# A change to a kernel

A Trainium2 kernel in Tile. Each change is traced through the code before it is run; then its result is given, and at the end why.

## The inputs

The reference program's inputs, by name, type and shape:

~~~text
L0_attn_x: float32 [4, 512, 512]
L0_attn_Wq: float32 [512, 512]
L0_attn_bq: float32 [512]
L0_attn_Wk: float32 [512, 512]
L0_attn_bk: float32 [512]
L0_attn_Wv: float32 [512, 512]
L0_attn_bv: float32 [512]
L0_attn_Wo: float32 [512, 512]
L0_attn_bo: float32 [512]
L0_ffn_gate_cp: float32 [8134]
L0_ffn_up_cp: float32 [8134]
L0_ffn_down_cp: float32 [8134]
~~~

## The kernel

This version passes the check below.

~~~python
import math
from collections import deque
from contextlib import ExitStack
import numpy as np
import concourse.bass as bass
import concourse.tile as tile
from concourse import mybir
from concourse.masks import make_identity
from concourse._compat import with_exitstack
F32 = mybir.dt.float32
I32 = mybir.dt.int32
AF = mybir.ActivationFunctionType
ALU = mybir.AluOpType
PSUM = bass.MemoryType.PSUM
P = 128
B, S, D, H = 4, 512, 512, 16
HD = D // H
INTER = 2048
EPS = 1e-5
NB = D // P
NTT = B * NB
NG = 4
NHG = H // NG
NEG = -3.0e38
LAG = 3
BIG = 3.4e38
SLOPES = [2.0 ** (-8.0 / H * (h + 1)) for h in range(H)]
NSAMP = INTER * D
NCTRL = max(16, int(NSAMP / 128.9))
GRID = np.linspace(0.0, NCTRL - 1.0, NSAMP, dtype=np.float64)
SEG = np.clip(np.floor(GRID).astype(np.int64), 0, NCTRL - 2)
NCG = 8
NCD = 20
NRT = INTER // P
Q32 = 32
ND = 64
NI = 4
NW, NW4 = 11, 4
NST = NW4 + 1
LINKS = [(0, 0), (2, 1), (1, 0), (2, 2), (1, 1), (3, 2), (4, 3), (3, 3)]
def control_parts(rows, cols, nc):
    seg = SEG.reshape(rows, cols)
    f = GRID.reshape(rows, cols) - seg
    f2, f3 = f * f, f * f * f
    h = (
        0.5 * (-f + 2.0 * f2 - f3),
        0.5 * (2.0 - 5.0 * f2 + 3.0 * f3),
        0.5 * (f + 4.0 * f2 - 3.0 * f3),
        0.5 * (f3 - f2),
    )
    rel = seg - seg[:, :1]
    assert rel.min() >= 0 and rel.max() + 4 <= nc
    phi = np.zeros((rows, nc, cols))
    rr, cc = np.meshgrid(np.arange(rows), np.arange(cols), indexing="ij")
    for k in range(4):
        phi[rr, rel + k, cc] = h[k]
    points = np.clip(seg[:, :1] - 1 + np.arange(nc)[None, :], 0, NCTRL - 1)
    return phi, rel, points
def first_knots(rows, cols):
    start = GRID.reshape(rows, cols)[:, 0]
    return (np.floor(start) + 1.0 - start) / (GRID[1] - GRID[0])
def pieces(rel, knot, rows):
    late = (np.ptp(knot[rows]) > 64.0) & (knot[rows] < 64.0)
    return rel[rows] - late[:, None]
def mixed(piece):
    return np.nonzero(piece.max(axis=0) != piece.min(axis=0))[0]
def cubics(samples):
    s = np.asarray(samples, np.float64)
    half = max(0.5 * np.ptp(s), 1.0)
    v = np.vander((s - s.mean()) / half, min(4, len(s)), increasing=True)
    return np.linalg.qr(v)[0]
def runs(samples):
    s = np.sort(np.asarray(samples, np.int64))
    return np.split(s, np.nonzero(np.diff(s) != 1)[0] + 1) if len(s) else []
def matched(options, room):
    owner = {}
    def place(i, seen):
        for slot in ((r, k) for r in options[i] for k in range(room[r])):
            if slot not in seen:
                seen.add(slot)
                if slot not in owner or place(owner[slot], seen):
                    owner[slot] = i
                    return True
        return False
    for i in range(len(options)):
        place(i, set())
    got = np.full(len(options), -1)
    for (r, _), i in owner.items():
        got[i] = r
    return got
def down_groups(rel):
    knot = first_knots(D, INTER)
    order = np.argsort(knot, kind="stable")
    for shift in range(D):
        groups = np.roll(order, -shift).reshape(NB, P)
        quarter = np.full(INTER, -1)
        for r in range(NB):
            m = mixed(pieces(rel, knot, groups[r]))
            if (quarter[m] >= 0).any():
                break
            quarter[m] = r
        room = [INTER // NB - int((quarter == r).sum()) for r in range(NB)]
        free = np.nonzero(quarter < 0)[0]
        if len(free) != sum(room) or min(room) < 0:
            continue
        beside = [set(quarter[max(s - 1, 0) : s + 2].tolist()) - {-1} for s in free]
        got = matched([sorted(o) for o in beside], room)
        alone = free[got < 0]
        lack = [r for r in range(NB) if (got == r).sum() < room[r]]
        if len(alone) == NI and len(lack) == 1:
            quarter[free] = np.where(got < 0, lack[0], got)
            parts = [runs(np.setdiff1d(np.nonzero(quarter == r)[0], alone)) for r in range(NB)]
            if all(4 * len(p) <= ND for p in parts):
                return groups, quarter, alone
    raise AssertionError("no such groups")
def row_order(quarter):
    knot = first_knots(INTER, D)
    order = np.zeros((NRT, NB, Q32), np.int64)
    for r in range(NB):
        i = np.nonzero(quarter == r)[0]
        order[:, r] = i[np.argsort(knot[i], kind="stable")].reshape(NRT, Q32)
    return np.sort(order, axis=2).reshape(NRT, P)
def window(g, w):
    return min(max(8 * g + 129 * w - 1, 0), D - NW)
def row_tables(order):
    phi, rel, points = control_parts(INTER, D, NCG)
    knot = first_knots(INTER, D)
    piece = [pieces(rel, knot, order[g]) for g in range(NRT)]
    coef = np.zeros((NRT, P, NCG, 2 * Q32))
    stretch = np.zeros((P, len(LINKS), NRT * 4))
    for g in range(NRT):
        mix = mixed(piece[g])
        mine = phi[order[g]]
        at = {}
        for w in range(NW4):
            for e in range(NW):
                at[window(g, w) + e] = w // 2 * Q32 + w % 2 * NW + e
        assert all(s in at for s in mix)
        for s in mix:
            coef[g, :, :, at[s]] = mine[:, :, s]
        for r in runs(np.setdiff1d(np.arange(D), mix)):
            assert not np.diff(piece[g][0, r]).any()
            n = sum(window(g, w) + NW // 2 < r[0] for w in range(NW4))
            basis = cubics(r)
            whole = np.zeros((D, 4))
            whole[r, : basis.shape[1]] = basis
            for k in range(basis.shape[1]):
                part, row = divmod(k * NST + n, 2 * NST)
                coef[g, :, :, part * Q32 + 2 * NW + row] = mine[:, :, r] @ basis[:, k]
            for x, (s, q) in enumerate(LINKS):
                if s == n:
                    stretch[:, x, 4 * g : 4 * g + 4] = whole[q * P : (q + 1) * P]
                    whole[q * P : (q + 1) * P] = 0.0
            assert not whole.any()
    return coef, stretch, points[order]
def down_tables(groups, quarter, alone, order):
    phi, rel, points = control_parts(D, INTER, NCD)
    knot = first_knots(D, INTER)
    tile_of = np.zeros(INTER, np.int64)
    row_of = np.zeros(INTER, np.int64)
    for g in range(NRT):
        tile_of[order[g]] = g
        row_of[order[g]] = np.arange(P)
    basis = np.zeros((P, NRT, ND))
    moments = np.zeros((D, NCD, NB, ND))
    single_parts = np.zeros((D, NI, NCD))
    for r in range(NB):
        o = 0
        for run in runs(np.setdiff1d(np.nonzero(quarter == r)[0], alone)):
            c = cubics(run)
            for other in range(NB):
                if other != r:
                    g = groups[other]
                    assert not np.diff(pieces(rel, knot, g)[:, run], axis=1).any()
                    moments[g, :, r, o : o + c.shape[1]] = phi[g][:, :, run] @ c
            basis[row_of[run], tile_of[run], o : o + c.shape[1]] = c
            o += c.shape[1]
        assert o <= ND
    for r in range(NB):
        if r != quarter[alone[0]]:
            single_parts[groups[r]] = phi[groups[r]][:, :, alone].transpose(0, 2, 1)
    parts, ranges = [], []
    for c in range(NCD):
        values = np.stack(
            [
                phi[groups[r], c][:, order[:, r * Q32 : (r + 1) * Q32].reshape(-1)]
                for r in range(NB)
            ]
        ).reshape(NB, P, NRT, Q32)
        mom = moments[groups.reshape(-1), c].reshape(NB, P, NB, ND)
        both = []
        for a in (values, mom):
            hit = np.nonzero(a.any(axis=(0, 1, 2)))[0]
            lo, hi = int(hit[0]), int(hit[-1]) + 1
            both.append((lo, hi))
            parts.append(a[:, :, :, lo:hi].reshape(NB, P, -1))
        ranges.append(both)
    singles = single_parts[groups].transpose(1, 0, 2, 3)
    at = [(int(tile_of[s]), int(row_of[s])) for s in alone]
    return basis, np.concatenate(parts, axis=2), ranges, points[groups], singles, at
def query_scales():
    s = np.zeros((P, NHG), np.float32)
    for h in range(H):
        s[(h % NG) * HD : (h % NG + 1) * HD, h // NG] = 1.0 / math.sqrt(HD) / SLOPES[h]
    return s
def single(a):
    return np.ascontiguousarray(a.astype(np.float32))
GROUPS, _quarter, _alone = down_groups(control_parts(D, INTER, NCD)[1])
APART = int(_quarter[_alone[0]])
HORDER = GROUPS.reshape(-1)
ORDER = row_order(_quarter)
_coef, _stretch, ROW_POINTS = row_tables(ORDER)
_basis, _down, DOWN_RANGES, DOWN_POINTS, _singles, ALONE = down_tables(
    GROUPS, _quarter, _alone, ORDER
)
COEF = single(_coef.transpose(2, 1, 0, 3))
STRETCH, BASIS, DOWN = single(_stretch), single(_basis), single(_down)
SINGLES = single(_singles)
QSCALE = query_scales()
def moment_rows(k, r):
    if k == 0:
        pair = 2 - r // 2 * 2
        return [(pair, 0), (pair + 1, ND)]
    if r == APART:
        return [(r ^ 1, (r ^ 1) % 2 * ND)]
    return [(r ^ 1, 0), (-1, ND)]
def in_order(tc):
    last = {}
    for ins in list(tc.nc.cur_bb.bb.instructions):
        if ins.engine == mybir.EngineType.SP:
            continue
        if ins.engine in last:
            tc.add_manual_dep(
                ins,
                last[ins.engine],
                mybir.DependencyInfo(mybir.DependencyClass.NoSync, mybir.DependencyReason.DATA),
                reason="in order",
            )
        last[ins.engine] = ins.name
@with_exitstack
def block_kernel(
    ctx: ExitStack,
    tc: tile.TileContext,
    xT: bass.AP,
    cols: bass.AP,
    Wo: bass.AP,
    xp: bass.AP,
    Wqp: bass.AP,
    Wkp: bass.AP,
    Wvp: bass.AP,
    rowpts: bass.AP,
    downpts: bass.AP,
    coef: bass.AP,
    stretch: bass.AP,
    basis: bass.AP,
    singles: bass.AP,
    downtab: bass.AP,
    out: bass.AP,
):
    nc = tc.nc
    xpf = xp.rearrange("b s d -> (b s) d")
    keep = ctx.enter_context(tc.tile_pool(name="keep", bufs=1))
    dram = ctx.enter_context(tc.tile_pool(name="dram", bufs=1, space=bass.MemoryType.DRAM))
    mid = [dram.tile([P, S], F32, name=f"mid{j}") for j in range(NTT)]
    xnT = {}
    samples = [dram.tile([D + Q32, S], F32, name=f"samples{b}") for b in range(B)]
    moments = [dram.tile([NRT * 4 * NST, S], F32, name=f"moments{b}") for b in range(B)]
    feat = {0: keep.tile([P, 2, NB, S], F32, name="feat")}
    wT = keep.tile([P, NB, 4, P], F32, name="wT")
    dR = keep.tile([P, NRT, P], F32, name="dR")
    dM = keep.tile([P, 2, NB, P], F32, name="dM")
    basist = keep.tile([P, NRT, ND], F32, name="basist")
    gpt = keep.tile([P, 2, NRT, NCG], F32, name="gpt")
    dpt = keep.tile([P, NB, NCD], F32, name="dpt")
    stretcht = keep.tile([P, len(LINKS), NRT * 4], F32, name="stretcht")
    ident = keep.tile([P, P], F32, name="ident")
    make_identity(nc, ident)
    wp = ctx.enter_context(tc.tile_pool(name="woset", bufs=1))
    xpp = ctx.enter_context(tc.tile_pool(name="xp", bufs=1))
    ctp = ctx.enter_context(tc.tile_pool(name="ctxT", bufs=1))
    xtp = ctx.enter_context(tc.tile_pool(name="xt", bufs=3))
    wsb = {}
    def load_w(name, w, pool):
        wsb[name] = pool.tile([P, NB, D], F32, name=f"w{name}")
        nc.sync.dma_start(out=wsb[name], in_=w.rearrange("(c p) d -> p c d", p=P))
    bcol = wp.tile([P, 5, NHG], F32, name="bcol")
    bocol, qs = bcol[:, 3], bcol[:, 4]
    bqs = wp.tile([P, NHG], F32, name="bqs")
    dist = wp.tile([P, S], F32, name="dist")
    NC = NRT * Q32 + NB * ND
    wd = wp.tile([P, NB, NC], F32, name="wd")
    ctxT = {}
    def proj(b, r, pool, tag):
        xt = []
        def load():
            xt.append(xtp.tile([P, S], F32, name="xt"))
            nc.sync.dma_start(out=xt[0], in_=xT[b, r * P : (r + 1) * P, :])
        def go():
            ps = pool.tile([P, S], F32, name=tag)
            for c in range(NB):
                nc.tensor.matmul(
                    ps,
                    lhsT=wsb["o"][:, c, r * P : (r + 1) * P],
                    rhs=ctxT[b][:, c, :],
                    start=(c == 0),
                    stop=(c == NB - 1),
                )
            nc.vector.scalar_tensor_tensor(
                xt[0], ps, bocol[:, r : r + 1], xt[0], ALU.add, ALU.add
            )
            nc.sync.dma_start(out=mid[b * NB + r], in_=xt[0])
        return [load, go]
    def keep_samples(b):
        nc.sync.dma_start(out=samples[b][:D].rearrange("(c p) s -> p c s", p=P), in_=xnT[b])
    def stretch_moments(b):
        banks = [ps_m.tile([P, S], F32, name="mm") for _ in range(3)]
        place = {0: (0, 0), 2: (0, 1), 1: (1, 0), 3: (1, 1), 4: (2, 0)}
        seen = set()
        for x, (s, q) in enumerate(LINKS):
            k, half = place[s]
            nc.tensor.matmul(
                banks[k][half * 64 : (half + 1) * 64, :],
                lhsT=stretcht[:, x, :],
                rhs=xnT[b][:, q, :],
                start=(s not in seen),
                stop=(s in seen or s in (0, NST - 1)),
            )
            seen.add(s)
        rows = moments[b].rearrange("(m s) d -> s m d", s=NST)
        for k, ps in enumerate(banks):
            n = 64 if k == 2 else P
            o = xtp.tile([P, S], F32, name="out", bufs=2)
            if k == 1:
                nc.scalar.copy(o[:n], ps[:n])
            else:
                nc.vector.tensor_copy(o[:n], ps[:n])
            for s, (at, half) in place.items():
                if at == k:
                    nc.sync.dma_start(out=rows[s], in_=o[half * 64 : (half + 1) * 64])
    def load_feat(b):
        for j in range(NB):
            for w in range(NW4):
                to = feat[b][j * Q32 + w % 2 * NW : j * Q32 + (w % 2 + 1) * NW, w // 2]
                at = [window(NB * q + j, w) for q in range(NB)]
                lo, hi = 0, NB
                if at[1] - at[0] != Q32:
                    lo = 1
                if at[3] - at[2] != Q32:
                    hi = NB - 1
                for q in [*range(lo), *range(hi, NB)]:
                    nc.sync.dma_start(out=to[:, q], in_=samples[b][at[q] : at[q] + NW])
                rows = samples[b][at[lo] : at[lo] + (hi - lo) * Q32]
                nc.sync.dma_start(
                    out=to[:, lo:hi], in_=rows.rearrange("(q r) d -> r q d", r=Q32)[:NW]
                )
            rows = moments[b].rearrange("(q r) d -> r q d", q=NB)
            for part in range(2):
                nc.sync.dma_start(
                    out=feat[b][j * Q32 + 2 * NW : (j + 1) * Q32, part],
                    in_=rows[(2 * j + part) * 2 * NST : (2 * j + part + 1) * 2 * NST],
                )
    with ExitStack() as att:
        spl = att.enter_context(tc.tile_pool(name="spl", bufs=2))
        attw = att.enter_context(tc.tile_pool(name="attw", bufs=1))
        qkp = att.enter_context(tc.tile_pool(name="qk", bufs=2))
        vp = att.enter_context(tc.tile_pool(name="v", bufs=2))
        sp = att.enter_context(tc.tile_pool(name="soft", bufs=1))
        tp = att.enter_context(tc.tile_pool(name="turn", bufs=1))
        stat = att.enter_context(tc.tile_pool(name="stat", bufs=4))
        ps_s = att.enter_context(tc.tile_pool(name="ps_s", bufs=NG, space=PSUM))
        ps_c = att.enter_context(tc.tile_pool(name="ps_c", bufs=1, space=PSUM))
        ps_m = att.enter_context(tc.tile_pool(name="ps_m", bufs=3, space=PSUM))
        xpt = {}
        def load_x(b):
            xpt[b] = xpp.tile([P, NB, D], F32, name="xp")
            for t in range(NB):
                r = (b * NB + t) * P
                nc.sync.dma_start(out=xpt[b][:, t], in_=xpf[r : r + P, :])
        singlet = attw.tile([P, NB, NI, NCD], F32, name="singlet")
        wsingle = attw.tile([P, NB, NI], F32, name="wsingle")
        load_x(0)
        load_w("v", Wvp, attw)
        nc.sync.dma_start(out=bcol, in_=cols)
        load_w("q", Wqp, attw)
        load_w("k", Wkp, attw)
        nc.sync.dma_start(out=gpt, in_=rowpts)
        nc.sync.dma_start(out=dpt, in_=downpts)
        nc.sync.dma_start(out=stretcht, in_=stretch)
        nc.sync.dma_start(out=basist, in_=basis)
        nc.sync.dma_start(out=singlet, in_=singles)
        nc.gpsimd.iota(
            dist,
            pattern=[[1, S]],
            base=1 - S,
            channel_multiplier=0,
            allow_small_or_imprecise_dtypes=True,
        )
        nc.gpsimd.affine_select(
            out=dist[:, S - P :],
            in_=dist[:, S - P :],
            pattern=[[-1, P]],
            compare_op=ALU.is_ge,
            fill=NEG,
            base=0,
            channel_multiplier=1,
        )
        def row_weight_steps():
            w2 = dR.rearrange("p (w a) (t x) -> p w (a t) x", w=2, x=2 * Q32)
            room = wd.rearrange("p r n -> p (r n)")
            size = NRT * 2 * Q32
            spare = [
                feat[0].rearrange("p h c s -> p (h c s)")[:, k * size : (k + 1) * size]
                for k in range(3)
            ]
            temps = [room[:, :size], room[:, size : 2 * size]]
            shaped = lambda a: a.rearrange("p (t x) -> p t x", x=2 * Q32)
            tabs = {}
            def load(c):
                def go():
                    tabs[c] = shaped(spare[c % 3])
                    nc.sync.dma_start(out=tabs[c], in_=coef[c])
                return go
            def term(c, w):
                tmp = w2[:, w] if c == 0 else shaped(temps[w])
                def times():
                    g = gpt[:, w, :, c : c + 1].to_broadcast([P, NRT, 2 * Q32])
                    nc.vector.tensor_tensor(tmp, tabs[c], g, ALU.mult)
                def plus():
                    nc.vector.tensor_tensor(w2[:, w], w2[:, w], tmp, ALU.add)
                return [times, plus] if c else [times]
            def turn_rows(q):
                def go():
                    ps = ps_m.tile([P, 4, P], F32, name="mm")
                    for w in range(2):
                        for part in range(2):
                            for k in range(NB):
                                nc.tensor.matmul(
                                    ps[k * Q32 : (k + 1) * Q32, 2 * w + part, :],
                                    lhsT=w2[:, w, NB * q + k, part * Q32 : (part + 1) * Q32],
                                    rhs=ident,
                                    start=True,
                                    stop=True,
                                )
                    nc.scalar.copy(wT[:, q], ps)
                return go
            steps = [(0.0, load(0)), (0.0, load(1))]
            for c in range(NCG):
                if c + 2 < NCG:
                    steps.append((0.0, load(c + 2)))
                for w in range(2):
                    steps += [(1.2, half) for half in term(c, w)]
            return steps, [(1.0, turn_rows(q)) for q in range(NB)]
        sizes = [(NRT * (y[1] - y[0]), NB * (m[1] - m[0])) for y, m in DOWN_RANGES]
        offsets = np.cumsum([0] + [v + m for v, m in sizes])
        PER = 2
        widest = int(max(offsets[c + PER] - offsets[c] for c in range(0, NCD, PER)))
        def down_steps():
            tabs = {}
            def clear():
                nc.gpsimd.memset(wd, 0.0)
            def load(r, c):
                def go():
                    lo, hi = int(offsets[c]), int(offsets[c + PER])
                    tabs[r, c] = spl.tile([P, widest], F32, name="tab")
                    nc.sync.dma_start(out=tabs[r, c][:, : hi - lo], in_=downtab[r, :, lo:hi])
                return go
            def term(r, c):
                def go():
                    tab = tabs[r, c - c % PER]
                    at = int(offsets[c] - offsets[c - c % PER])
                    for part, n in enumerate(sizes[c]):
                        lo, hi = DOWN_RANGES[c][part]
                        cut = slice(0, NRT * Q32) if part == 0 else slice(NRT * Q32, NC)
                        groups = NRT if part == 0 else NB
                        w = wd[:, r, cut].rearrange("p (t x) -> p t x", t=groups)[:, :, lo:hi]
                        nc.vector.scalar_tensor_tensor(
                            w,
                            tab[:, at : at + n].rearrange("p (t x) -> p t x", t=groups),
                            dpt[:, r, c : c + 1],
                            w,
                            ALU.mult,
                            ALU.add,
                        )
                        at += n
                return go
            def turn_values(q):
                def go():
                    ps = ps_m.tile([P, NB, P], F32, name="mm")
                    for k in range(NB):
                        g = NB * q + k
                        for r in range(NB):
                            nc.tensor.matmul(
                                ps[r * Q32 : (r + 1) * Q32, k, :],
                                lhsT=wd[:, r, g * Q32 : (g + 1) * Q32],
                                rhs=ident,
                                start=True,
                                stop=True,
                            )
                    nc.scalar.copy(dR[:, NB * q : NB * (q + 1)], ps)
                return go
            def single_terms():
                cp = dpt.rearrange("p r (o c) -> p r o c", o=1).to_broadcast([P, NB, NI, NCD])
                nc.vector.tensor_tensor(singlet, singlet, cp, ALU.mult)
                nc.vector.tensor_reduce(
                    wsingle, singlet, axis=mybir.AxisListType.X, op=ALU.add
                )
            def turn_moments(k):
                def go():
                    ps = ps_m.tile([P, NB, P], F32, name="mm")
                    for r in range(NB):
                        m = wd[:, r, NRT * Q32 :].rearrange("p (t x) -> p t x", x=ND)
                        for src, lo in moment_rows(k, r):
                            w = wsingle[:, r, :] if src < 0 else m[:, src, :]
                            nc.tensor.matmul(
                                ps[lo : lo + w.shape[1], r, :],
                                lhsT=w,
                                rhs=ident,
                                start=True,
                                stop=True,
                            )
                    for r in range(NB):
                        for src, lo in moment_rows(k, r):
                            rows = slice(lo, lo + (NI if src < 0 else ND))
                            nc.scalar.copy(dM[rows, k, r], ps[rows, r])
                return go
            loads = [(r, c) for r in range(NB) for c in range(0, NCD, PER)]
            steps = [(0.0, clear), (0.0, load(*loads[0])), (0.0, load(*loads[1]))]
            for n, (r, c0) in enumerate(loads):
                steps += [(0.7, term(r, c)) for c in range(c0, c0 + PER)]
                if n + 2 < len(loads):
                    steps.append((0.0, load(*loads[n + 2])))
            steps.append((0.8, single_terms))
            steps += [(1.0, turn_values(q)) for q in range(NB)]
            return steps + [(1.0, turn_moments(k)) for k in range(2)]
        mean = wp.tile([P, NTT, 2], F32, name="mean")
        rstd = wp.tile([P, NTT], F32, name="rstd")
        variance, ready = {}, {}
        def stat_steps(b):
            r = rstd[:, b * NB : (b + 1) * NB]
            def moments_of(t):
                st = stat.tile([P, 6], F32, name="st")
                nc.vector.bn_stats(st, xpt[b][:, t])
                nc.vector.bn_aggr(mean[:, b * NB + t], st)
            def guess():
                variance[b] = var = stat.tile([P, NB], F32, name="var")
                nc.vector.tensor_scalar_add(var, mean[:, b * NB : (b + 1) * NB, 1], EPS)
                nc.vector.tensor_scalar(
                    r.bitcast(I32), var.bitcast(I32), -0.5, float(0x5F3759DF), ALU.mult, ALU.add
                )
            def better():
                nw = stat.tile([P, NB], F32, name="nw")
                nc.vector.tensor_tensor(nw, r, r, ALU.mult)
                nc.vector.tensor_tensor(nw, nw, variance[b], ALU.mult)
                nc.vector.tensor_scalar(nw, nw, -0.5, 1.5, ALU.mult, ALU.add)
                nc.vector.tensor_tensor(r, r, nw, ALU.mult)
            return [lambda t=t: moments_of(t) for t in range(NB)] + [guess] + 4 * [better]
        def first_stats(t0):
            r = rstd[:, t0 : t0 + 2]
            def moments_of(t):
                st = stat.tile([P, 6], F32, name="st")
                nc.vector.bn_stats(st, xpt[0][:, t])
                nc.vector.bn_aggr(mean[:, t], st)
            def root():
                variance[t0] = var = stat.tile([P, NB], F32, name="var")[:, :2]
                nc.vector.tensor_scalar_add(var, mean[:, t0 : t0 + 2, 1], EPS)
                nc.scalar.activation(r, var, AF.Sqrt)
            def better():
                inv = stat.tile([P, NB], F32, name="inv")[:, :2]
                nc.vector.reciprocal(inv, r)
                nw = stat.tile([P, NB], F32, name="nw")[:, :2]
                nc.vector.tensor_tensor(nw, inv, inv, ALU.mult)
                nc.vector.tensor_tensor(nw, nw, variance[t0], ALU.mult)
                nc.vector.tensor_scalar(nw, nw, -0.5, 1.5, ALU.mult, ALU.add)
                nc.vector.tensor_tensor(r, inv, nw, ALU.mult)
            return lambda: moments_of(t0), lambda: moments_of(t0 + 1), root, better
        def norm(b, t):
            def go():
                j = b * NB + t
                xn = tp.tile([P, D], F32, name="xn", bufs=2)
                ready[b, t] = xn
                nc.vector.tensor_scalar(
                    xn,
                    xpt[b][:, t],
                    mean[:, j, 0:1],
                    rstd[:, j : j + 1],
                    ALU.subtract,
                    ALU.mult,
                )
            def turn_it():
                xn = ready.pop((b, t))
                if t == 0:
                    xnT[b] = xtp.tile([P, NB, S], F32, name="xnT", bufs=2)
                ps = ps_m.tile([P, NB, P], F32, name="mm")
                for cb in range(NB):
                    nc.tensor.transpose(ps[:, cb, :], xn[:, cb * P : (cb + 1) * P], ident)
                nc.scalar.copy(xnT[b][:, :, t * P : (t + 1) * P], ps)
            return go, turn_it
        qk, vals = {}, {}
        def project(name, b, hg):
            def go():
                ps = ps_m.tile([P, S], F32, name="mm")
                for c in range(NB):
                    nc.tensor.matmul(
                        ps,
                        lhsT=wsb[name][:, c, hg * P : (hg + 1) * P],
                        rhs=xnT[b][:, c, :],
                        start=(c == 0),
                        stop=(c == NB - 1),
                    )
                o = qkp.tile([P, S], F32, name=f"{name}T")
                g = slice(hg, hg + 1)
                if name == "q":
                    nc.scalar.activation(o, ps, AF.Identity, bias=bqs[:, g], scale=qs[:, g])
                else:
                    nc.scalar.activation(o, ps, AF.Identity, bias=bcol[:, 1, g])
                qk[b, hg, name] = o
            return go
        def value(b, t):
            def go():
                if t == 0:
                    vals[b] = vp.tile([P, NB, D], F32, name="v")
                ps = ps_m.tile([P, D], F32, name="mm")
                for c in range(NB):
                    nc.tensor.matmul(
                        ps,
                        lhsT=xnT[b][:, c, t * P : (t + 1) * P],
                        rhs=wsb["v"][:, c, :],
                        start=(c == 0),
                        stop=(c == NB - 1),
                    )
                nc.vector.tensor_copy(vals[b][:, t, :], ps)
            return go
        units = [(b, hg, i) for b in range(B) for hg in range(NHG) for i in range(NB)]
        soft, pT, banks = {}, {}, {}
        def scores(u):
            b, hg, i = u
            nk = (i + 1) * P
            if i != 1:
                banks[b, hg] = [ps_s.tile([P, S], F32, name="s") for _ in range(NG)]
                for k, at in ((0, 0), (1, P)) if i == 0 else ((i, 0),):
                    for j in range(NG):
                        rows = slice(j * HD, (j + 1) * HD)
                        nc.tensor.matmul(
                            banks[b, hg][j][:, at : at + (k + 1) * P],
                            lhsT=qk[b, hg, "q"][rows, k * P : (k + 1) * P],
                            rhs=qk[b, hg, "k"][rows, : (k + 1) * P],
                            start=True,
                            stop=True,
                        )
            at = P if i == 1 else 0
            ps = [bank[:, at : at + nk] for bank in banks[b, hg]]
            p = sp.tile([P, NG, nk], F32, name=f"p{i}")
            low = stat.tile([P, NG], F32, name="low")
            total = stat.tile([P, NG], F32, name="sum")
            for j in range(NG):
                nc.vector.tensor_tensor_reduce(
                    out=p[:, j, :nk],
                    in0=ps[j],
                    in1=dist[:, S - nk :],
                    scale=-SLOPES[hg * NG + j],
                    scalar=BIG,
                    op0=ALU.add,
                    op1=ALU.min,
                    accum_out=low[:, j : j + 1],
                )
            soft[u] = p, low, total
        def exponentials(u, heads):
            p, low, total = soft[u]
            nk = (u[2] + 1) * P
            for j in heads:
                nc.scalar.activation(
                    p[:, j, :nk],
                    p[:, j, :nk],
                    AF.Exp,
                    bias=low[:, j : j + 1],
                    scale=-1.0,
                    accum_out=total[:, j : j + 1],
                )
        def normalize(u):
            p, _, total = soft[u]
            nk = (u[2] + 1) * P
            inv = stat.tile([P, NG], F32, name="inv")
            nc.vector.reciprocal(inv, total)
            for j in range(NG):
                nc.gpsimd.tensor_scalar(
                    p[:, j, :nk], p[:, j, :nk], inv[:, j : j + 1], 1.0, ALU.mult, ALU.mult
                )
        def turn(u, c):
            b, hg, i = u
            if i == c:
                pT[b, hg, c] = tp.tile([P, NG, (NB - c) * P], F32, name=f"pT{c}")
            p = soft[u][0]
            ps = ps_m.tile([P, NG, P], F32, name="mm")
            for j in range(NG):
                nc.tensor.transpose(ps[:, j, :], p[:, j, c * P : (c + 1) * P], ident)
            out = pT[b, hg, c][:, :, (i - c) * P : (i - c + 1) * P]
            if c % 2:
                nc.vector.tensor_copy(out, ps)
            else:
                nc.scalar.copy(out, ps)
        def values(b, hg):
            ps = ps_c.tile([P, S], F32, name="c")
            for c in range(NB):
                w = pT.pop((b, hg, c))
                for j in range(NG):
                    nc.tensor.matmul(
                        ps[j * HD : (j + 1) * HD, c * P :],
                        lhsT=vals[b][:, c, hg * P + j * HD : hg * P + (j + 1) * HD],
                        rhs=w[:, j, :],
                        start=(c == 0),
                        stop=(c == NB - 1),
                    )
            if hg == 0:
                if b == B - 1:
                    room = wd.rearrange("p r n -> p (r n)")[:, : NB * S]
                    ctxT[b] = room.rearrange("p (c s) -> p c s", c=NB)
                else:
                    ctxT[b] = ctp.tile([P, NB, S], F32, name="ctxT")
            def keep_it():
                nc.scalar.activation(
                    ctxT[b][:, hg], ps, AF.Identity, bias=bcol[:, 2, hg : hg + 1]
                )
            return keep_it
        items = {n: [] for n in range(len(units) + LAG)}
        small = {n: [] for n in range(len(units) + LAG)}
        early = {n: [] for n in range(len(units) + LAG)}
        def project_out(b, spots):
            for r, n in enumerate(spots):
                load, go = proj(b, r, ps_m, "mm")
                items[n - 2].append(load)
                (early if n % NB == NB - 1 else items)[n].append(go)
        for b in range(B):
            at = 4 * NHG * b
            for hg in range(NHG):
                nb, nh = divmod(b * NHG + hg + 1, NHG)
                if nb < B:
                    items[at + 4 * hg - (b > 0 and hg == 1)].append(project("q", nb, nh))
                    items[at + 4 * hg + 1].append(project("k", nb, nh))
            if b == 0:
                items[0].pop()
                items[0], items[1] = items[1], []
                for n, t in ((1, 1), (2, 2), (3, 3)):
                    items[n].append(value(0, t))
            elif b < B - 1:
                project_out(b - 1, [at + n for n in (4, 5, 6, 7)])
            else:
                project_out(b - 1, [at + n for n in (4, 6, 13, 14)])
            if b + 1 < B:
                for t in range(NB):
                    go, turn_it = norm(b + 1, t)
                    small[at + 7 + t].append(go)
                    items[at + 8 + t].append(turn_it)
                for n, t in ((10, 0), (11, 1), (14, 2), (15, 3)):
                    items[at + n].append(value(b + 1, t))
                for n, step in zip((1, 2, 3, 4, 5, 5, 6, 6, 7), stat_steps(b + 1)):
                    small[at + n].append(step)
                if b + 2 < B:
                    items[at + 11].append(lambda b=b: load_x(b + 2))
        for b in range(B):
            at = 4 * NHG * b
            items[max(at - 4, 0)].append(lambda b=b: keep_samples(b))
            items[[9, 18, 34, 50][b]].append(lambda b=b: stretch_moments(b))
        items[52].append(lambda: load_feat(0))
        (row_terms, row_turns), down = row_weight_steps(), down_steps()
        weights = deque(row_terms + down[:3] + row_turns + down[3:])
        warm = ps_m.tile([P, NB, P], F32, name="mm")
        for k in range(16):
            nc.tensor.matmul(warm[:, k % NB, :], lhsT=ident, rhs=ident, start=True, stop=True)
        one, two = first_stats(0), first_stats(2)
        for step in (*one[:3], two[0], one[3]):
            step()
        norms = [norm(0, t) for t in range(NB)]
        norms[0][0]()
        norms[1][0]()
        norms[0][1]()
        for step in two[1:]:
            step()
        norms[1][1]()
        norms[2][0]()
        norms[3][0]()
        value(0, 0)()
        nc.vector.tensor_tensor(bqs, bcol[:, 0], qs, ALU.mult)
        norms[2][1]()
        norms[3][1]()
        project("q", 0, 0)()
        project("k", 0, 0)()
        project("q", 0, 1)()
        load_x(1)
        load_w("o", Wo, wp)
        def some_weights(us):
            while weights and us > 0.0:
                cost, step = weights.popleft()
                step()
                us -= cost
        for n in range(len(units) + LAG):
            u = units[n] if n < len(units) else None
            old = units[n - LAG] if n >= LAG else None
            if 0 <= n - 1 < len(units):
                normalize(units[n - 1])
            if u:
                scores(u)
            for step in early[n]:
                step()
            keep_it = None
            if n % NB == NB - 1 and n >= NB + LAG:
                g = n // NB - 1
                keep_it = values(g // NHG, g % NHG)
                exponentials(u, range(NG - 1))
                keep_it()
                exponentials(u, range(NG - 1, NG))
            turns = list(range(old[2] + 1)) if old else []
            for c in turns[:1]:
                turn(old, c)
            if u and not keep_it:
                exponentials(u, range(2))
            for c in turns[1:2]:
                turn(old, c)
            if u and not keep_it:
                exponentials(u, range(2, NG))
            budget = 0.0 if n < NB else (2.4, 2.4, 1.2, 2.4)[n % NB] - 0.6 * len(small[n])
            some_weights(0.5 * budget)
            for step in items[n]:
                step()
            for c in turns[2:]:
                turn(old, c)
            for step in small[n]:
                step()
            some_weights(0.5 * budget)
            if old:
                soft.pop(old)
        assert not weights
        values(B - 1, NHG - 1)()
    featp = ctx.enter_context(tc.tile_pool(name="feat", bufs=1))
    dzp = ctx.enter_context(tc.tile_pool(name="dz", bufs=1))
    dxp = ctx.enter_context(tc.tile_pool(name="dx", bufs=2))
    midp = ctx.enter_context(tc.tile_pool(name="midp", bufs=NB))
    actp = ctx.enter_context(tc.tile_pool(name="actp", bufs=NB + 1))
    intp = ctx.enter_context(tc.tile_pool(name="intp", bufs=6 * NB))
    ps_g = ctx.enter_context(tc.tile_pool(name="ps_g", bufs=NB, space=PSUM))
    ps_o = ctx.enter_context(tc.tile_pool(name="ps_o", bufs=NB, space=PSUM))
    def product(b, q, w):
        ps = [ps_g.tile([P, S], F32, name="g") for _ in range(NB)]
        for part in range(2):
            for k in range(NB):
                rows = slice(k * Q32, (k + 1) * Q32)
                nc.tensor.matmul(
                    ps[k],
                    lhsT=wT[rows, q, 2 * w + part, :],
                    rhs=feat[b][rows, part, q, :],
                    start=(part == 0),
                    stop=(part == 1),
                )
        return ps
    acts, inner, own, sums, res, dz, beside = {}, {}, {}, {}, {}, {}, {}
    spot = [r for r in range(NB) if r != APART].index
    def gate(b, q):
        for k, ps in enumerate(product(b, q, 0)):
            acts[k] = actp.tile([P, S], F32, name="act")
            nc.scalar.activation(acts[k], ps, AF.Silu)
    def up(b, q):
        for k, ps in enumerate(product(b, q, 1)):
            o = intp.tile([P, S], F32, name="inner")
            nc.vector.tensor_tensor(o, ps, acts.pop(k), ALU.mult)
            inner[b, NB * q + k] = o
            for j, (g, p) in enumerate(ALONE):
                if g == NB * q + k:
                    nc.sync.dma_start(
                        out=apart(b)[ND + j : ND + j + 1],
                        in_=o[p : p + 1].rearrange("p (o s) -> p o s", o=1).to_broadcast(
                            [1, NB - 1, S]
                        ),
                    )
    def apart(b):
        if b not in beside:
            beside[b] = dxp.tile([ND + NI, NB - 1, S], F32, name="dx")
        return beside[b]
    def inner_moments(b, tiles):
        for g in tiles[::2]:
            if g == 0:
                own[b] = [ps_o.tile([P, S], F32, name="o") for _ in range(NB)]
            for r in range(NB):
                for half in range(2):
                    rows = slice(r * Q32, (r + 1) * Q32)
                    nc.tensor.matmul(
                        own[b][r][half * ND : (half + 1) * ND, :],
                        lhsT=basist[rows, g + half, :],
                        rhs=inner[b, g + half][rows, :],
                        start=(g == 0),
                        stop=(g == NRT - 2),
                    )
        if tiles[-1] == NRT - 1:
            ps = own.pop(b)
            dz[b] = [dzp.tile([P, S], F32, name=f"dz{k}") for k in range(2)]
            dx = apart(b)
            halves = [dz[b][r // 2][r % 2 * ND : (r % 2 + 1) * ND] for r in range(NB)]
            for half, bank in zip(halves, ps):
                nc.scalar.copy(half, bank[ND:])
            for half, bank in zip(halves, ps):
                nc.vector.tensor_tensor(half, bank[:ND], half, ALU.add)
            for r, half in enumerate(halves):
                if r ^ 1 != APART:
                    nc.scalar.copy(dx[:ND, spot(r ^ 1)], half)
    def down_values(b, tiles, pool, tag):
        for g in tiles:
            if g == 0:
                sums[b] = [pool.tile([P, S], F32, name=tag) for _ in range(NB)]
                for r in range(NB):
                    res[b, r] = midp.tile([P, S], F32, name="res")
                    nc.sync.dma_start(out=res[b, r], in_=mid[b * NB + r])
            o = inner.pop((b, g))
            for r in range(NB):
                rows = slice(r * Q32, (r + 1) * Q32)
                nc.tensor.matmul(
                    sums[b][r],
                    lhsT=dR[rows, g, :],
                    rhs=o[rows, :],
                    start=(g == 0),
                    stop=False,
                )
    def down_moments(b):
        dx = beside.pop(b)
        for r in range(NB):
            nc.tensor.matmul(
                sums[b][r], lhsT=dM[:, 0, r], rhs=dz[b][1 - r // 2], start=False, stop=False
            )
            if r == APART:
                rows = slice((r ^ 1) % 2 * ND, ((r ^ 1) % 2 + 1) * ND)
                rhs = dz[b][r // 2][rows]
            else:
                rows = slice(0, ND + NI)
                rhs = dx[:, spot(r)]
            nc.tensor.matmul(sums[b][r], lhsT=dM[rows, 1, r], rhs=rhs, start=False, stop=True)
            o = res.pop((b, r))
            nc.vector.tensor_tensor(o, sums[b][r], o, ALU.add)
            nc.sync.dma_start(out=out[b, r * P : (r + 1) * P, :], in_=o)
    last = [proj(B - 1, r, ps_o, "o") for r in range(NB)]
    for load, _ in last[:3]:
        load()
    first_plan = (
        "F G0 P0 U0 P1 G1 P2 U1 P3 G2 M0:4 U2 M4:6 G3 M6:8 U3"
    )
    plan = (
        "F G0 m8:12 U0 m12:16 G1 R0:4 U1 R4:8 G2 R8:13 U2 R13:16 S G3 M0:6 U3 M6:8"
    )
    last_plan = (
        "G0 m8:12 U0 m12:16 G1 R0:4 U1 R4:8 G2 R8:13 U2 R13:16 S G3 M0:6 U3"
    )
    end_plan = "m6:16 E S"
    def carry_out(b, steps):
        for step in steps.split():
            kind, which = step[0], step[1:]
            tiles = range(*map(int, which.split(":"))) if ":" in which else None
            if kind == "G":
                gate(b, int(which))
            elif kind == "U":
                up(b, int(which))
            elif kind == "P":
                last[int(which)][1]()
                if int(which) == 0:
                    last[3][0]()
            elif kind == "M":
                inner_moments(b, tiles)
            elif kind == "m":
                inner_moments(b - 1, tiles)
            elif kind == "F":
                feat[b + 1] = (keep if b % 2 else featp).tile([P, 2, NB, S], F32, name="feat")
                load_feat(b + 1)
            elif kind == "R":
                down_values(b - 1, tiles, ps_o, "o")
            elif kind == "E":
                down_values(b - 1, range(NRT), ps_g, "g")
            else:
                down_moments(b - 1)
    for b in range(B):
        carry_out(b, first_plan if b == 0 else plan if b + 1 < B else last_plan)
    carry_out(B, end_plan)
def kernel(**inputs):
    import concourse.bacc as _bacc
    from concourse.bass_utils import run_bass_kernel_spmd as _run
    given = {}
    x = np.asarray(inputs["L0_attn_x"])
    given["xp"] = x
    given["xT"] = np.ascontiguousarray(x[:, :, HORDER].transpose(0, 2, 1))
    given["Wo"] = np.ascontiguousarray(np.asarray(inputs["L0_attn_Wo"])[:, HORDER])
    by_columns = lambda a: np.asarray(a).reshape(NHG, P).T
    biases = [by_columns(inputs[f"L0_attn_b{k}"]) for k in "qkv"]
    biases.append(by_columns(np.asarray(inputs["L0_attn_bo"])[HORDER]))
    given["cols"] = np.ascontiguousarray(np.stack(biases + [QSCALE], axis=1).astype(np.float32))
    for k in "qkv":
        given[f"W{k}p"] = np.asarray(inputs[f"L0_attn_W{k}"])
    gate, up, down = (np.asarray(inputs[f"L0_ffn_{k}_cp"]) for k in ("gate", "up", "down"))
    rows = np.stack([gate[ROW_POINTS], up[ROW_POINTS]])
    given["rowpts"] = np.ascontiguousarray(rows.transpose(2, 0, 1, 3))
    given["downpts"] = np.ascontiguousarray(down[DOWN_POINTS].transpose(1, 0, 2))
    given["coef"], given["stretch"], given["basis"] = COEF, STRETCH, BASIS
    given["singles"] = SINGLES
    given["downtab"] = DOWN
    nc = _bacc.Bacc("TRN2", target_bir_lowering=False, num_devices=1)
    arrays, args = {}, []
    for name in (
        "xT cols Wo xp Wqp Wkp Wvp rowpts downpts coef stretch basis singles downtab"
    ).split():
        a = given[name]
        arrays[f"in_{name}_dram"] = a
        args.append(
            nc.dram_tensor(
                f"in_{name}_dram", a.shape, mybir.dt.from_np(a.dtype), kind="ExternalInput"
            ).ap()
        )
    args.append(nc.dram_tensor("out_dram", (B, D, S), F32, kind="ExternalOutput").ap())
    with tile.TileContext(nc) as tc:
        block_kernel(tc, *args)
        in_order(tc)
    done = np.asarray(_run(nc, [arrays], core_ids=[0]).results[0]["out_dram"])
    return np.ascontiguousarray(done[:, np.argsort(HORDER), :].transpose(0, 2, 1))
~~~

## The check

Each version is built for the chip and then run in the instruction-level simulator with its race detector on. The run must end, and the outputs must be finite and agree with the reference within bounds. A version can fail by a data race, a semaphore race, a deadlock, NaN or inf, wrong values, a read of memory that it has not written, or a refusal by the build. The simulator fills memory that was never written with NaN and refuses most reads of bytes that still belong to an earlier tile. Tile gives a tile its slot at its first write; tiles of one tag take their slots in the order in which the code first writes them, while other ready work may be reordered; a deadlock over slots is found when the kernel is built. The race detector takes semaphore waits and drains, with what follows from them, as order. Queue order serves between TensorE's matmuls and transposes, except in the row-tile case below; on another engine it does not order a compute instruction's write after an earlier compute instruction's read, whatever the distance. It also counts as data races, when nothing orders them, two engines on one PSUM bank and 32-partition quadrant, reads included; two matmuls from different row tiles of one tiling mode into one bank and quadrant; and two Pool instructions in which different Q7 cores both read or both write the same 16 partitions, the cores being counted from each operand's start partition. A wait on an engine's compute instruction covers its earlier compute instructions. Most reads of SBUF or PSUM bytes last written under another tensor's name are refused, padding included.

## Change 1, to the kernel above

~~~diff
--- before.py
+++ after.py
@@ -759,7 +759,7 @@
         for b in range(B):
             at = 4 * NHG * b
             items[max(at - 4, 0)].append(lambda b=b: keep_samples(b))
-            items[[9, 18, 34, 50][b]].append(lambda b=b: stretch_moments(b))
+            items[(20, 18, 34, 60)[b]].append(lambda b=b: stretch_moments(b))
         items[52].append(lambda: load_feat(0))
         (row_terms, row_turns), down = row_weight_steps(), down_steps()
         weights = deque(row_terms + down[:3] + row_turns + down[3:])
@@ -937,7 +937,7 @@
     for load, _ in last[:3]:
         load()
     first_plan = (
-        "F G0 P0 U0 P1 G1 P2 U1 P3 G2 M0:4 U2 M4:6 G3 M6:8 U3"
+        "F G0 P0 U0 P1 G1 P2 U1 G2 M0:4 U2 P3 M4:6 G3 M6:8 U3"
     )
     plan = (
         "F G0 m8:12 U0 m12:16 G1 R0:4 U1 R4:8 G2 R8:13 U2 R13:16 S G3 M0:6 U3 M6:8"
~~~

### Trace

1. The hunks.
 - Hunk 1: the list that places `stretch_moments(b)` goes from 9, 18, 34, 50 to 20, 18, 34, 60. It touches reads of `xnT[b]` (tag "xnT", bufs=2), three `ps_m` tiles "mm" (bufs=3), "out" tiles (bufs=2), and DRAM `moments[0]` and `moments[3]`.
 - Hunk 2: in `first_plan`, P3 moves from before G2 to after `M0:4 U2`. It touches tag "o" of `ps_o` (bufs=NB=4), an `xt` tile, `mid[15]` and the order of the TensorE, VectorE and ScalarE queues.

2. Does `xnT[0]` still exist at item 20? `xnT[b+1]` is created by `turn_it` with t=0 in `items[at + 8]`: `xnT[1]` at 8, `xnT[2]` at 24, `xnT[3]` at 40. With two slots, `xnT[2]` takes the slot of `xnT[0]` at 24. The read at 20 comes before that, and the last other reader of `xnT[0]` is earlier. For b=3 the read at 60 has no `xnT[4]` behind it. This closes.

3. Do the readers of the moments still follow the writers? `items[52].append(lambda: load_feat(0))` reads `moments[0]`, now written at 20. `load_feat(3)` runs at the F of the b=2 plan, after the attention section, and `moments[3]` is written at 60. The list is indexed over `len(units) + LAG` = 67 items, so 60 exists and is run. This closes.

4. Can the three "mm" tiles of `stretch_moments` block at the new places? `items[20]` holds out-projection go 0 of batch 0, the load for r=2, then the stretch. `items[60]` holds the load for r=3 of batch 2, then the stretch. Each earlier "mm" tile has its last access in an instruction written before the stretch begins, so three slots can be freed. First writes go bank 0, 1, 2 (s=0, then s=1, then s=4), which is creation order. Nothing else takes an "mm" tile inside the function. This closes.

5. P3 and its input. `last[3][0]` is still called in P0, after `last[0][1]()`. The fourth `xt` takes the slot that tile 0 frees once it is stored to `mid[12]`. Three slots, with P1 and P2 draining independently: closed. `mid[15]` is first read by `down_values(3, ...)` in the end plan, much later.

6. P3 and its PSUM tile. `go` does `ps = pool.tile([P, S], F32, name=tag)` with `ps_o`, "o". What else holds "o" at that point? P0, P1 and P2 take slots 0, 1 and 2, and each is freed by its `scalar_tensor_tensor`. Then `M0:4` calls `inner_moments(0, range(0, 4))`. At g=0 it does `own[b] = [ps_o.tile([P, S], F32, name="o") for _ in range(NB)]`, and the loop over r=0..3 writes all four at once with `start=(g == 0)`. So slots 3, 0, 1, 2 are all held by `own[0]`.

7. When is `own[0]` released? Its readers stand under `if tiles[-1] == NRT - 1:`, that is tile 15. In `first_plan` the calls end at tiles 3, 5 and 7. Tiles 8 to 11 and 12 to 15 are the `m8:12` and `m12:16` of the next plan. So all four slots stay taken until `m12:16` of batch 1, after more matmuls at g=4, 6, ..., 14.

8. P3 is now written between `M0:4` and `M4:6`. Its first matmul needs a fifth "o" slot. The slot frees only after the ScalarE and VectorE reads of `own[0]`, which need the matmul with `stop=(g == NRT - 2)`. Could the scheduler let those matmuls pass P3? `in_order` adds for every engine except SP a dependency of each instruction on the one before it. TensorE's M4:6 matmuls therefore come after P3's. P3 waits for the release, the release waits for M4:6 and later, and those wait for P3: a closed cycle.

9. Is there spare room? `ps_g` has 4 banks and `ps_o` has 4, which fills the eight that the Trainium skill's PSUM page gives per partition. The "g" tiles are another pool and lend nothing. In the old order P0 to P3 all ended before `M0:4`, so four slots sufficed.

10. Weighing: hunk 1 closes on the tag "xnT" count. Hunk 2 asks for five live "o" tiles with four slots, and the pinned TensorE order makes the cycle certain on every schedule. No data-value fault is reached before it. The forecast is a deadlock over slots, found when the kernel is built.

Verdict before the run: it deadlocks (chance of passing: 3 in 100).

### Result

The version deadlocked.

~~~text
DeadlockException: Deadlock detected!
Tile feat_4628 (needed by I-4629, InstDMACopy from kernel.py::351) is waiting for a slot of tag 'feat' (without tag= or offset=, a tile's tag is its name) of pool 'keep' (bufs=1); all of that tag's slots are held by feat_84.
Tile feat_4993 (needed by I-4994, InstDMACopy from kernel.py::351) is waiting for a slot of tag 'feat' (without tag= or offset=, a tile's tag is its name) of pool 'feat' (bufs=1); all of that tag's slots are held by feat_4370.
Tile res_5131 (needed by I-5132, InstDMACopy from kernel.py::909) is waiting for a slot of tag 'res' (without tag= or offset=, a tile's tag is its name) of pool 'midp' (bufs=4); all of that tag's slots are held by res_4766, res_4768, res_4770, res_4772.
Tile o_4564 (needed by I-4565, InstMatmult from kernel.py::301) is waiting for a slot of tag 'o' (without tag= or offset=, a tile's tag is its name) of pool 'ps_o' (bufs=4); all of that tag's slots are held by o_4524, o_4525, o_4526, o_4527.
If the tiles on a line above must be live at the same time, raise bufs= for their tag or give some of them another tag.
  line 1011, in kernel: with tile.TileContext(nc) as tc:
~~~

## Trying a fix

Steps 6 to 8 found this: o_4564, wanted by matmul I-4565 in P3, waits while o_4524 to o_4527, the four tiles of own[0], hold ps_o (bufs=4). P3 must precede `M0:4`; placing it just after G2 keeps it later than before.

~~~diff
--- before.py
+++ after.py
@@ -938,5 +938,5 @@
         load()
     first_plan = (
-        "F G0 P0 U0 P1 G1 P2 U1 G2 M0:4 U2 P3 M4:6 G3 M6:8 U3"
+        "F G0 P0 U0 P1 G1 P2 U1 G2 P3 M0:4 U2 M4:6 G3 M6:8 U3"
     )
     plan = (
~~~

P3 now takes the fourth "o" slot, and its `scalar_tensor_tensor` frees that slot without needing any moment matmul, so `own[0]` can follow with four slots. G2 uses only the "g" banks and adds no wait on P3. The moved stretches at 20 and 60 remain: `xnT[0]` lives until 24, and three "mm" tiles suffice. A race there that the deadlock hid is the small remaining risk. Chance of passing: 95 in 100.

The patched version passed the check.

The run confirms that with P3 after G2 and the stretches still at 20, 18, 34 and 60 the version passes; it was not run on a chip. The patch cures the cycle but gives up P3 behind `M0:4 U2`. "P3 must precede `M0:4`" is too strong: by the code, after `m12:16` and before `R0:4` in the steps of b = 1 would also do, untried. It would need a plan string for b = 1 alone, since `plan` also runs for b = 2 and P3 may run only once. No run tested hunk 1 alone.

## Why change 1 failed

The deciding rule, that a tile waits until a slot of its tag is free, is in the message; the pinned order is in `in_order`. Before the change, P3 was the last user of "o" ahead of `M0:4`, so its slot came free without any moment matmul. The `feat` and `res` lines are consequences: SP is exempt from `in_order`, so its loads are tried ahead of the stuck matmul.

On a chip. The build stops while the instructions are being ordered, so no program exists and nothing reaches a chip.

The trace in hindsight. The forecast was right. Step 8 decided it, resting on steps 6 and 7.

One point of step 1 is false, without weight for the forecast: moving P3 does not change the order of the ScalarE queue, because P3 consists of TensorE matmuls, one VectorE `scalar_tensor_tensor` and a DMA on SP.

Recounted, and holding: 64 + 3 = 67 item lists; `xnT[2]` first written in item 24, after the read in item 20; `M` calls ending at tiles 3, 5 and 7; `mid[15]` for batch 3, r=3.

The patched version keeps the `stretch_moments` places 20, 18, 34 and 60 and passes, which agrees with steps 2 to 4, though no run tested that hunk by itself. Step 5's `xt` and `mid[15]` reasoning passed with P3 after G2; no run got past the build with P3 in the place that change 1 gave it.

To carry over. When a step that takes a PSUM tile is moved past the opening of a long accumulation in the same tag, count the tag's live tiles up to the accumulation's last reader, since its slots stay taken until then. If engine order is pinned, check whether the matmuls that finish the accumulation come after the moved step.
